# A change to a kernel

A Trainium2 kernel in raw Bass. Each change is traced through the code before it is run; then its result is given, and at the end why.

## The inputs

From the reference program:

~~~python
kernel_name = 'mk_adj_preln_d1_adj_r2_80d248'
_drawn_inputs = setup_inputs
def setup_inputs(seed: int=0):
    np.random.seed(seed)
    _w = jnp.asarray
    def _rec_inputs():
        import jax
        import jax.numpy as jnp
        _gk = jax.random.key(seed)
        x = -0.0004776 + 1.001 * jax.random.normal(jax.random.fold_in(_gk, 1), (1354, 512), jnp.float32)
        _a = jax.random.bernoulli(jax.random.fold_in(_gk, 2), 0.00590842, (1354, 1354))
        _a = jnp.logical_or(_a, jnp.swapaxes(_a, -1, -2))
        _a = jnp.logical_or(_a, jnp.eye(1354, dtype=bool))
        _af = _a.astype(jnp.float32)
        adj = _af
        return (x, adj)
    x, adj = _rec_inputs()
    def _L0_gnn_setup():
        import jax, jax.numpy as jnp
        import numpy as np
        N, H, E, HEADS = (1500, 512, 10000, 8)
        DK = H // HEADS
        key = jax.random.key(seed)
        k1, k2, k3, k4 = jax.random.split(key, 4)
        inst_feature = jax.random.normal(k1, (N, H), dtype=jnp.float32)
        rel_pair_index = jax.random.randint(k2, (E, 2), 0, N, dtype=jnp.int64)
        agg = jnp.zeros((N, N), dtype=jnp.float32)
        agg = agg.at[rel_pair_index[:, 0], rel_pair_index[:, 1]].set(1.0)
        agg = agg.at[jnp.arange(N), jnp.arange(N)].set(1.0)
        std = float(np.sqrt(2.0 / (H + DK)))
        Wq = jax.random.normal(k3, (H, H), dtype=jnp.float32) * std
        Wk = jax.random.normal(k4, (H, H), dtype=jnp.float32) * std
        bq = jnp.zeros((H,), dtype=jnp.float32)
        bk = jnp.zeros((H,), dtype=jnp.float32)
        return {'inst_feature': inst_feature, 'aggregator_matrix': agg, 'rel_pair_index': rel_pair_index, 'Wq': Wq, 'bq': bq, 'Wk': Wk, 'bk': bk}
    _L0_gnn_all = _L0_gnn_setup()
    _L0_gnn_in = {k: v for k, v in _L0_gnn_all.items() if k in ('rel_pair_index', 'Wq', 'bq', 'Wk', 'bk')}
    del _L0_gnn_all
    return {'x': x, 'adj': adj, 'L0_gnn_rel_pair_index': _L0_gnn_in['rel_pair_index'], 'L0_gnn_Wq': _L0_gnn_in['Wq'], 'L0_gnn_bq': _L0_gnn_in['bq'], 'L0_gnn_Wk': _L0_gnn_in['Wk'], 'L0_gnn_bk': _L0_gnn_in['bk']}
def setup_inputs(seed=0):
    import zlib
    import numpy as np
    out = dict(_drawn_inputs(seed))
    spreads = {'L0_gnn_bq': (0.0, 0.8), 'L0_gnn_bk': (0.0, 0.8)}
    factors = {'L0_gnn_Wq': 8.0, 'L0_gnn_Wk': 8.0}
    for name, (base, spread) in spreads.items():
        noise = np.random.default_rng([zlib.crc32(name.encode()), seed]).standard_normal(out[name].shape)
        drawn = base * np.exp(spread * noise) if base else spread * noise
        out[name] = jnp.asarray(drawn.astype(out[name].dtype))
    for name, factor in factors.items():
        out[name] = (out[name] * factor).astype(out[name].dtype)
    return out
~~~

## The kernel

This version passes the check below. Parts that the changes do not touch are left out, as marked.

~~~python
def build(nc, x, adj, pairs, Wq, bq, Wk, bk, out, h_dram, ah_dram, pair_dram):
    import numpy as np
    import concourse.bass as bass
    from concourse import mybir
    from contextlib import ExitStack
    fp32, fp16, bf16, i32 = mybir.dt.float32, mybir.dt.float16, mybir.dt.bfloat16, mybir.dt.int32
    ALU, ACT, AX = mybir.AluOpType, mybir.ActivationFunctionType, mybir.AxisListType
    P = 128
    N, H = x.shape
    HEADS = 8
    DK = H // HEADS
    T = (N + P - 1) // P
    LAST = N - (T - 1) * P
    FULL = T - 1
    EVEN = LAST // 16 * 16
    CC = H // P
    E = pairs.shape[0]
    EP = P
    EC = (E + EP - 1) // EP
    EFULL = E // EP
    ELAST = E - EFULL * EP
    SLOTS = 128
    TOP = 8
    EPS = 1e-5
    DIAG = 1e-7
    SCALE = 1.0 / DK ** 0.5
    SPLIT = 2048.0
    W_SPLIT = 256.0
    W_SQUARES = 250.0 ** 2
    E0 = float(np.exp(np.float32(0.0) - np.float32(DIAG)))
    OWN_TERM = 2.0 ** -24
    assert E0 == 1.0 - OWN_TERM
    RADIX = 2048
    ROUND = 8388608.0
    NOWHERE = 1 << 22
    BIG = 1e38
    GROUPS = [(0, 2), (2, 5), (5, 8), (8, T)]
    ABUF, TBUF = 4, 3
    FIRST = 8
    PIECES = [(0, 1), (1, CC)]
    ACT_SPLITS = 9
    UNTESTED = 34
    TESTED = EFULL - UNTESTED
    OWN = 5
    CAP = OWN + 1
    BATCH = 4
    BATCHES = TESTED // BATCH
    TEST_TILE = 5
    TEST_FROM = 4
    FLIP0, FLIP1 = 7, 9
    EARLY = 3
    SPREAD_TILE = 6
    WHOLE = 12582912.0
    def rows(t):
        return P if t < FULL else LAST
    def pieces(t):
        return [(0, P)] if t < FULL else [(0, EVEN), (EVEN, LAST)]
    def flat(ap):
        return ap.rearrange("a b -> (a b)").rearrange("(n o) -> n o", o=1)
    def norm_parts(a, b):
        return [(a, b, P)] if b < T else [(a, FULL, P), (FULL, T, LAST)]
    ctx = ExitStack()
    with ctx:
        def sb(name, shape, dt=fp32):
            return ctx.enter_context(nc.sbuf_tensor(name, shape, dt))
        def pb(name, shape, dt=fp32):
            return ctx.enter_context(nc.psum_tensor(name, shape, dt))
        def sem(name):
            return ctx.enter_context(nc.semaphore(name))
        pair_i = sb("pair_i", [EP, EC, 2], i32)
        pair_f = sb("pair_f", [EP, EC, 2])
        neg = sb("neg", [EP, EC, 2])
        inside = sb("inside", [EP, EC, 2])
        pair_in = sb("pair_in", [EP, EC, 2])
        pair_at = sb("pair_at", [EP, EC])
        pair_at_i = sb("pair_at_i", [EP, EC], i32)
        counts_pair = sb("counts_pair", [EP, EC])
        pair_code = sb("pair_code", [EP, EC])
        adj_at = sb("adj_at", [EP, UNTESTED + 1])
        hit_code = sb("hit_code", [EP, UNTESTED + 1 + CAP])
        hit_one = sb("hit_one", [EP, UNTESTED + 1 + CAP], fp16)
        hit_part = sb("hit_part", [EP, 1], fp16)
        class_near = sb("class_near", [EP, TESTED, 2])
        classes = sb("classes", [EP, 2, TESTED], fp16)
        class_rows = sb("class_rows", [2 * TESTED, EP], fp16)
        bit_scale = sb("bit_scale", [EP, TESTED], i32)
        bit_at = sb("bit_at", [EP, TESTED])
        cand_code = sb("cand_code", [EP, TESTED])
        cand_rest = sb("cand_rest", [EP, TESTED])
        cand_part = sb("cand_part", [EP, 1])
        cand_top = sb("cand_top", [EP, 2 * TOP])
        cand_near = sb("cand_near", [EP, 2 * TOP])
        cand_at = sb("cand_at", [EP, 2 * TOP])
        cand_at_i = sb("cand_at_i", [EP, 2 * TOP], i32)
        adj_cand = sb("adj_cand", [EP, CAP])
        more_pair = sb("more_pair", [EP, TOP, 2], fp16)
        more_part = sb("more_part", [EP, 1], fp16)
        more_slot = sb("more_slot", [EP, 2])
        more_at = sb("more_at", [EP, 1])
        more_at_i = sb("more_at_i", [EP, 1], i32)
        own_part = sb("own_part", [P, 1])
        top_code = sb("top_code", [EP, TOP])
        top_near = sb("top_near", [EP, TOP])
        top_pair = sb("top_pair", [EP, TOP, 2], fp16)
        hit_count = sb("hit_count", [EP, 3], fp16)
        col_less_row = sb("col_less_row", [P, P])
        slot_less_s = sb("slot_less_s", [P, TOP, SLOTS], fp16)
        ident = sb("ident", [P, P])
        ident16 = sb("ident16", [P, P], fp16)
        before16 = sb("before16", [P, P], fp16)
        ones16 = sb("ones16", [P, P], fp16)
        own_term = sb("own_term", [P, P], bf16)
        own_rows = sb("own_rows", [P, 1])
        after = sb("after", [P, P])
        ones = sb("ones", [P, P])
        head_mask = sb("head_mask", [P, 2, P])
        bias_in_col = sb("bias_in_col", [P, 2, CC])
        bias_scaled = sb("bias_scaled", [P, 2, CC])
        xt = sb("xt", [P, T, H])
        ht = sb("ht", [P, T, H])
        h_parts = sb("h_parts", [P, T, 2, H], fp16)
        h_hi, h_lo = h_parts[:, :, 0, :], h_parts[:, :, 1, :]
        stats = sb("stats", [P, T, 6])
        mv = sb("mv", [P, T, 2])
        var_eps = sb("var_eps", [P, T])
        std = sb("std", [P, T])
        rstd = sb("rstd", [P, T])
        nmr = sb("nmr", [P, T])
        w_space = sb("w_space", [P, 4 * CC * H])
        late = w_space[:, 0:2 * CC * H].rearrange("p (k h) -> p k h", h=H)
        w_parts = w_space[:, 2 * CC * H:4 * CC * H].bitcast(fp16).rearrange("p (n s o c e) -> p n s o c e", n=2, s=2, o=CC, e=P)
        space16 = w_space[:, :].bitcast(fp16)
        a_flip = space16[:, 0:(FLIP1 - FLIP0) * T * P].rearrange("p (k j i) -> p k j i", j=T, i=P)
        onehot = space16[:, 0:2 * TESTED * P].rearrange("p (e i) -> p e i", i=P)
        at = 2 * TESTED * P
        any_row = space16[:, at:at + N]
        at += N
        power = space16[:, at:at + T * P].rearrange("p (c i) -> p c i", i=P)
        at += T * P
        packed = space16[:, at:at + P]
        at += P
        assert at <= 8 * CC * H
        w_square = sb("w_square", [P, CC])
        w_total = sb("w_total", [P, 1])
        wide_w = sb("wide_w", [P, 1])
        a_space = sb("a_space", [P, ABUF * N])
        a_raw = a_space[:, 0:ABUF * N].rearrange("p (k n) -> p k n", k=ABUF)
        w_raw = a_space[:, 0:2 * CC * H].rearrange("p (n o c) -> p n o c", n=2, o=CC)
        a16 = sb("a16", [P, T, N], fp16)
        w16 = a16[:].rearrange("p t n -> p (t n)")[:, 0:4 * CC * H].rearrange("p (s n k) -> p n s k", n=2, s=2)
        def w16_tiles(n, half):
            return ((2 * half + n + 1) * CC * H + N - 1) // N
        a_t = sb("a_t", [P, TBUF, T, P], fp16)
        def turned(t):
            return t if t < FLIP0 else t - (FLIP1 - FLIP0)
        ah = sb("ah", [P, T, H])
        count = sb("count", [P, T])
# ... lines 158 to 283 left out
        a_turned = sem("a_turned")
        a_t_kept = sem("a_t_kept")
        a_flipped = [sem(f"a_flipped{t}") for t in range(FLIP0, FLIP1)]
        ah_done = sem("ah_done")
        ah_kept = sem("ah_kept")
# ... lines 289 to 335 left out
        MARKS = 2 * TESTED * P
        marks = pair_dram[MARKS:MARKS + P * T, :]
        x_tiles = x[0:FULL * P, :].rearrange("(t p) c -> p t c", p=P)
        h_tiles = h_dram[0:FULL * P, :].rearrange("(t p) c -> p t c", p=P)
        d_zero = sem("d_zero")
        d_cleared = sem("d_cleared")
# ... lines 342 to 371 left out
        d_entered = sem("d_entered")
        k_t = a16[:, 2:2 + 2 * CC, :].rearrange("p t n -> p (t n)").bitcast(fp32).rearrange("p (o n) -> p o n", o=CC)
        planes = xt[:].rearrange("p t c -> p (t c)")[:, 0:4 * N].rearrange("p (k n) -> p k n", k=4)
        upper, lower, z, acc = (planes[:, k, :] for k in range(4))
        adj_rows, work, col_less_p = (a_raw[:, k, :] for k in range(3))
        pair_rows, zeros = a16[:, 0, :], a16[:, 1, :]
        parts_rows, x_rows = parts_sub, x_sub
        parts_rows_flat = parts_rows[:].rearrange("p s c -> p (s c)")
# ... lines 380 to 384 left out
        SA = 1024
# ... lines 386 to 397 left out
        def over_row_tiles(engine, body):
            with engine.Fori(0, FULL) as t:
                body(t, t * P)
            body(FULL, N - P)
        def over_flag(engine):
            engine.wait_ge(over_taken, 1)
            return engine.value_load(over_i[0:1, 0:1], min_val=0, max_val=1)
        def all_entered(engine):
            engine.drain().then_inc(d_entered, 1)
            engine.wait_ge(d_entered, 5)
        def dense_sync(sp, flag):
            with sp.If(flag > 0):
                all_entered(sp)
                sp.wait_ge(rows_written, 16)
                sp.wait_ge(d_zero, 1)
                with sp.Fori(0, FULL) as t:
                    sp.dma_start(pair_grid[bass.ts(t, P), :], zeros).then_inc(d_cleared, 16)
                sp.dma_start(pair_grid[FULL * P:N, :], zeros[0:LAST, :]).then_inc(d_cleared, 16)
                with nc.allow_non_contiguous_dma("4 values per partition"):
                    for n, b in enumerate((bq, bk)):
# ... lines 418 to 420 left out
                def keys(t, r0):
                    sp.dma_start(parts_rows_flat, h_dram[bass.ds(r0, P), :]).then_inc(k_in, 16)
                    sp.wait_ge(k_turned, t + 1)
                    sp.sem_inc(d_next, 1)
                def tile(t, r0):
                    sp.dma_start(adj_rows, adj[bass.ds(r0, P), :]).then_inc(d_in, 16)
                    sp.dma_start(pair_rows, pair_grid[bass.ds(r0, P), :]).then_inc(d_in, 16)
                    sp.dma_start(parts_rows_flat, h_dram[bass.ds(r0, P), :]).then_inc(d_in, 16)
                    sp.dma_start(x_rows[:], x[bass.ds(r0, P), :]).then_inc(d_in, 16)
                    sp.wait_ge(d_y_ready, t + 1)
                    sp.dma_start(out[bass.ds(r0, P), :], y[:]).then_inc(d_stored, 16)
                    sp.wait_ge(d_stored, t * 16 + 16)
                    sp.sem_inc(d_next, 1)
# ... lines 434 to 436 left out
        def dense_gpsimd(pool, flag):
            with pool.If(flag > 0):
                all_entered(pool)
                nc.gpsimd.iota(col_less_p, [[1, N]], base=0, channel_multiplier=-1,
                               allow_small_or_imprecise_dtypes=True).then_inc(d_iota, 1)
                pool.wait_ge(d_cleared, 16 * T)
                with pool.Fori(0, EC) as c:
                    pool.wait_ge(d_col, c + 1)
                    pool.sem_inc(d_col_seen, 1)
                    pool.indirect_dma_start(pair_dram, bass.IndirectOffsetOnAxis(ap=one_at[:], axis=0), one16[:], None,
                                            bounds_check=N * N - 1, oob_is_err=False).then_inc(d_scattered, 16)
                    pool.wait_ge(d_scattered, c * 16 + 16)
# ... lines 449 to 455 left out
                def keys(t, r0):
                    act.wait_ge(k_turned, t + 1)
                    nc.scalar.activation(h_rows_t, p_w[0][:].rearrange("p (c s) -> p c s", c=CC),
                                         ACT.Copy, scale=1.0 / SPLIT).then_inc(k_h_kept, 1)
                    act.wait_ge(kt_done, t + 1)
                    for o in range(CC):
                        ins = nc.scalar.activation(k_t[:, o, bass.ds(r0, P)], p_w[1][:, o * P:(o + 1) * P],
                                                   ACT.Identity, bias=bias_col[:, 1, o:o + 1])
                    ins.then_inc(kt_kept, 1)
# ... lines 465 to 487 left out
                def turn():
                    for c in range(CC):
                        for half in range(2):
                            ins = nc.tensor.matmul(p_w[0][:, c * P:(c + 1) * P], parts_rows[:, half, c * P:(c + 1) * P],
                                                   ident16[:], start=(half == 0), stop=(half == 1))
                    return ins
                def project(n):
                    for o in range(CC):
                        for c in range(CC):
                            ins = nc.tensor.matmul(p_w[1][:, o * P:(o + 1) * P], w_t[:, n, c, o * P:(o + 1) * P],
                                                   h_rows_t[:, c, :], start=(c == 0), stop=(c == CC - 1))
                    return ins
                def keys(t, r0):
                    pe.wait_ge(k_in, t * 16 + 16)
                    turn().then_inc(k_turned, 1)
                    pe.wait_ge(k_h_kept, t + 1)
                    project(1).then_inc(kt_done, 1)
                    pe.wait_ge(kt_kept, t + 1)
# ... lines 506 to 542 left out
        def dense_vector(dve, flag):
            V = nc.vector
            STEPS = 9 + 5 * HEADS
            with dve.If(flag > 0):
                all_entered(dve)
                def chain(base):
                    count = [0]
                    def then_wait(ins):
                        count[0] += 1
                        ins.then_inc(d_step, 1)
                        dve.wait_ge(d_step, base + count[0])
                    return then_wait, count
# ... lines 555 to 610 left out
        def _(sp):
# ... lines 612 to 615 left out
            for g, (a, b) in enumerate(GROUPS):
                full = min(b, FULL)
                sp.dma_start(xt[:, a:full, :], x_tiles[:, a:full, :]).then_inc(x_in[g], 16)
                if b == T:
                    for i0, i1 in pieces(FULL):
                        sp.dma_start(xt[i0:i1, FULL, :], x[FULL * P + i0:FULL * P + i1, :]).then_inc(x_in[g], 16)
            def load_a(t):
                if t >= ABUF:
                    sp.wait_ge(a_masked, t - ABUF + 1)
                for i0, i1 in pieces(t):
                    sp.dma_start(a_raw[i0:i1, t % ABUF, :], adj[t * P + i0:t * P + i1, :]).then_inc(a_in[t % ABUF], 16)
# ... lines 627 to 630 left out
            with nc.allow_non_contiguous_dma("one value per row"):
                sp.dma_start(diag[:, 0:FULL], own[0:FULL * P, :].rearrange("(t p) o -> p (t o)", p=P)).then_inc(diag_in, 16)
                sp.dma_start(diag[0:LAST, FULL:T], own[FULL * P:N, :]).then_inc(diag_in, 16)
            def spread(n):
                a, b = n * TESTED, (n + 1) * TESTED
                sp.dma_start(onehot[:, a:b, :].rearrange("p e i -> p (e i)"),
                             pair_dram[a * P:b * P, :].rearrange("(o n) i -> o (n i)", o=1).broadcast_to(
                                 [P, TESTED * P])).then_inc(class_spread[n], 16)
# ... lines 639 to 644 left out
            def store_features(g):
                a, b = GROUPS[g]
                sp.wait_ge(h_split, b)
                full = min(b, FULL)
                sp.dma_start(h_tiles[:, a:full, :],
                             h_parts[:, a:full, :, :].rearrange("p t s c -> p t (s c)")).then_inc(h_stored, 16)
                if b == T:
                    for i0, i1 in pieces(FULL):
                        sp.dma_start(h_dram[FULL * P + i0:FULL * P + i1, :],
                                     h_parts[i0:i1, FULL, :, :].rearrange("p s c -> p (s c)")).then_inc(h_stored, 16)
            store_features(0)
            store_features(1)
# ... lines 657 to 664 left out
            def turn_w(s, ready):
                for n in range(2):
                    sp.wait_ge(ready, n + 1)
                    sp.dma_start(w_parts[:, n, s, :, :, :].rearrange("p o c e -> p (o c) e"), w16[:, n, s, :],
                                 transpose=True).then_inc(w_turned[n], 16)
            def store_sums(u):
                sp.wait_ge(ah_kept, u + 1)
                for i0, i1 in pieces(u):
                    sp.dma_start(ah_rows[u * P + i0:u * P + i1, :],
                                 ah[i0:i1, u, :]).then_inc(ah_stored, 16)
            def store_rows(u):
                sp.wait_ge(o_ready, u + 1)
                for i0, i1 in pieces(u):
                    sp.dma_start(out[u * P + i0:u * P + i1, :], xt[i0:i1, u, :]).then_inc(o_stored, 16)
            sp.wait_ge(bits_done, 1)
            for t in range(FLIP0, FLIP1):
                sp.dma_start(a_flip[:, t - FLIP0, :, :],
                             a16[:].rearrange("p t n -> p (t n)")[:, t * N:t * N + T * P],
                             transpose=True).then_inc(a_flipped[t - FLIP0], 16)
            for u in range(5):
                store_sums(u)
# ... lines 686 to 715 left out
            def one_value_each(dst, at):
                return pool.indirect_dma_start(dst, None, flat(adj), bass.IndirectOffsetOnAxis(ap=at, axis=0))
# ... lines 718 to 754 left out
        def _(act):
            def high_w(n):
                nc.scalar.activation(w16[:, n, 0, :], w_raw[:, n, :, :].rearrange("p o c -> p (o c)"), ACT.Copy,
                                     scale=W_SPLIT).then_inc(w_high, 1)
            def square_w(m):
                if m >= 2:
                    act.wait_ge(w_squared, m - 1)
                nc.scalar.activation(hs_t[:, m % 2, :, :, :].rearrange("p c s e -> p (c s e)"),
                                     w_raw[:].rearrange("p n o c -> p (n o c)")[:, m * 2 * H:(m + 1) * 2 * H],
                                     ACT.Square, accum_out=w_square[:, m:m + 1]).then_inc(w_squared, 1)
            act.wait_ge(zero_ready, 1)
            nc.scalar.activation(warm[:], zero_w[:], ACT.Sqrt)
            def deviations(g):
                act.wait_ge(var_ready, g + 1)
                for u, v, r in norm_parts(*GROUPS[g]):
                    last = nc.scalar.activation(std[0:r, u:v], var_eps[0:r, u:v], ACT.Sqrt)
                last.then_inc(std_ready, 1)
            def features(g, a, b):
                act.wait_ge(x_in[g], 48 if GROUPS[g][1] == T else 16)
                act.wait_ge(norm_ready, g + 1)
                for t in range(a, b):
                    r = rows(t)
                    nc.scalar.activation(ht[0:r, t, :], xt[0:r, t, :], ACT.Relu, bias=nmr[0:r, t:t + 1],
                                         scale=rstd[0:r, t:t + 1]).then_inc(h_ready, 1)
            def high_parts(t0, t1):
                for t in range(t0, t1):
                    act.wait_ge(h_ready, t + 1)
                    nc.scalar.activation(h_hi[:, t, :], ht[:, t, :], ACT.Copy, scale=SPLIT).then_inc(h_hi_ready, 1)
            def keep_a(t):
                r = rows(t)
                act.wait_ge(a_turned, turned(t) + 1)
                if t >= TBUF:
                    act.wait_ge(ah_done, t - TBUF + 1)
                nc.scalar.activation(a_t[:, t % TBUF, 0:FULL, 0:r],
                                     p_tr[:, 0:FULL * P].rearrange("p (j i) -> p j i", i=P)[:, :, 0:r], ACT.Copy)
                nc.scalar.activation(a_t[0:LAST, t % TBUF, FULL, 0:r],
                                     p_tr[0:LAST, FULL * P:FULL * P + r], ACT.Copy).then_inc(a_t_kept, 1)
            def count_a(t):
                r = rows(t)
                act.wait_ge(a_masked, t + 1)
                if t >= 1:
                    act.wait_ge(a_counted, t)
                nc.scalar.activation(count_junk[0:r, :], a16[0:r, t, :], ACT.Copy,
                                     accum_out=count[0:r, t:t + 1]).then_inc(a_counted, 1)
            def keep_ah(t):
                r = rows(t)
                act.wait_ge(ah_done, t + 1)
                nc.scalar.activation(ah[0:r, t, :], p_sums[t][0:r, :], ACT.Copy,
                                     scale=1.0 / SPLIT).then_inc(ah_kept, 1)
            def keep_hs(n):
                for m, (a, b) in enumerate(PIECES):
                    act.wait_ge(hs_turned, 2 * n + m + 1)
                    nc.scalar.activation(hs_t[:, n, a:b, :, :], p_turn[m], ACT.Copy).then_inc(hs_kept, 1)
            def powers():
                act.wait_ge(ident_ready, 1)
                for c in range(T):
                    last = nc.scalar.activation(power[:, c, :], ident16[:], ACT.Copy, scale=float(1 << c))
                last.then_inc(power_ready, 1)
            act.wait_ge(class_turned, 1)
            nc.scalar.activation(class_rows[:], p_class, ACT.Copy).then_inc(class_kept, 1)
            act.wait_ge(class_kept, 1)
            act.dma_start(pair_dram[0:2 * TESTED * P, :].rearrange("(e i) o -> e (i o)", i=P),
                          class_rows[:]).then_inc(class_stored, 16)
            deviations(0)
            features(0, 0, 2)
            high_parts(0, 2)
            deviations(1)
            features(1, 2, 5)
            high_parts(2, 4)
            high_parts(4, 5)
            keep_a(0)
            deviations(2)
            features(2, 5, 7)
            keep_a(1)
            features(2, 7, 8)
            high_parts(5, 8)
            deviations(3)
            keep_a(2)
            features(3, 8, 9)
            high_parts(8, ACT_SPLITS)
            features(3, 9, T)
            count_a(0)
            count_a(1)
            keep_ah(0)
            keep_a(3)
            keep_ah(1)
            keep_ah(2)
            keep_a(4)
            powers()
            count_a(2)
            keep_ah(3)
            keep_a(5)
            count_a(3)
            count_a(4)
            keep_ah(4)
            keep_a(6)
            for u in range(5, T):
                count_a(u)
            act.wait_ge(w_in, 32)
            act.wait_ge(any_ready, T - 1)
            act.wait_ge(a_counted, T)
            act.wait_ge(a_turned, w16_tiles(1, 0))
            high_w(0)
            keep_ah(5)
            high_w(1)
            square_w(0)
            square_w(1)
            keep_ah(6)
            square_w(2)
            square_w(3)
            keep_ah(7)
            keep_a(9)
            keep_ah(8)
            keep_a(10)
            nc.scalar.activation(warm[:], zero_w[:], ACT.Exp)
            keep_ah(9)
            keep_hs(0)
            keep_hs(1)
            keep_ah(10)
            act.wait_ge(q_done, 1)
            act.wait_ge(consts, 1)
            for o in range(CC):
                ins = nc.scalar.activation(q_s[:, o, :], p_q[:, o, :], ACT.Identity, bias=bias_scaled[:, 0, o:o + 1],
                                           scale=SCALE / (SPLIT * W_SPLIT) ** 2)
            ins.then_inc(q_kept, 1)
            act.wait_ge(expo_ready, 1)
            nc.scalar.activation(ex[:], expo[:], ACT.Exp, scale=-1.0).then_inc(ex_ready, 1)
            flag = over_flag(act)
            act.wait_ge(got_ah, 16)
            act.wait_ge(wts_ready, 1)
            for n in range(2):
                cols = slice(n * H // 2, (n + 1) * H // 2)
                nc.scalar.activation(n_row[:, cols], ah_sub[:, cols], ACT.Copy,
                                     scale=wts[:, 0:1]).then_inc(n_row_ready, 1)
            dense_scalar(act, flag)
        @block.tensor
        def _(pe):
            def turn_a(t):
                r = rows(t)
                pe.wait_ge(a_masked, t + 1)
                if t >= 1:
                    pe.wait_ge(a_t_kept, turned(t))
                for j in range(T):
                    last = nc.tensor.transpose(p_tr[0:rows(j), j * P:j * P + r],
                                               a16[0:r, t, j * P:j * P + rows(j)], ident16[0:r, 0:r])
                last.then_inc(a_turned, 1)
            products = [(j, half) for j in range(T) for half in (h_hi, h_lo)]
            def sum_neighbours(t, first, end):
                r = rows(t)
                if first == 0 < end:
                    pe.wait_ge(h_split, t + 1)
                    nc.tensor.matmul(p_sums[t][0:r, :], own_term[0:r, 0:r], h_hi[0:r, t, :], start=True, stop=False)
                for n in range(first, end):
                    j, half = products[n]
                    if t < EARLY and half is h_hi:
                        pe.wait_ge(h_split, j + 1)
                    last = nc.tensor.matmul(p_sums[t][0:r, :], (a_flip[:, t - FLIP0] if FLIP0 <= t < FLIP1 else a_t[:, t % TBUF])[0:rows(j), j, 0:r],
                                            half[0:rows(j), j, :], start=False, stop=(n == 2 * T - 1))
                if first < end == 2 * T:
                    last.then_inc(ah_done, 1)
            pe.wait_ge(ident_ready, 2)
            pe.wait_ge(classes_ready, 1)
            nc.tensor.transpose(p_class, classes[:].rearrange("p n e -> p (n e)"), ident16[:]).then_inc(class_turned, 1)
            def pack_any():
                pe.wait_ge(power_ready, 1)
                pe.wait_ge(any_ready, T - 1)
                for c in range(T):
                    last = nc.tensor.matmul(p_packed[:, 0:rows(c)], power[:, c, :], any_row[:, c * P:c * P + rows(c)],
                                            start=(c == 0), stop=(c == T - 1))
                last.then_inc(packed_done, 1)
            def test(b):
                if b >= 2:
                    pe.wait_ge(test_picked, b - 1)
                nc.tensor.matmul(p_w[b % 2][:], packed, onehot[:, b * BATCH:(b + 1) * BATCH, :], start=True,
                                 stop=True).then_inc(test_done, 1)
            def bits(b):
                pe.wait_ge(test_picked, b + 1)
                for c in range(b * BATCH, (b + 1) * BATCH):
                    last = nc.tensor.matmul(p_bits[:, c:c + 1], onehot[:, TESTED + c, :], ones16[:, 0:1], start=True,
                                            stop=True)
                if b == BATCHES - 1:
                    last.then_inc(bits_done, 1)
            def start_with_others():
                pe.wait_ge(same_ready, 1)
                pe.wait_ge(hs_kept, 4)
                for n in range(2):
                    nc.tensor.matmul(p_srow[n][:, :].rearrange("p (h e) -> p h e", e=P), ident16[:],
                                     other_row16[:].rearrange("p (o e) -> p o e", o=1).broadcast_to([P, HEADS // 2, P]),
                                     start=True, stop=False)
            def turn_parts(n, parts):
                for m, (a, b) in enumerate(PIECES):
                    if n:
                        pe.wait_ge(hs_kept, m + 1)
                    for c in range(a, b):
                        for half in range(2):
                            last = nc.tensor.transpose(p_turn[m][:, c - a, half, :], parts[:, half, c * P:(c + 1) * P],
                                                       ident16[:])
                    last.then_inc(hs_turned, 1)
            def project(dst, n, o0, o1, m):
                for c in range(*PIECES[m]):
                    if c == PIECES[m][0]:
                        pe.wait_ge(hs_kept, 2 * n + m + 1)
                    for o in range(o0, o1):
                        for w_half, h_half in ((0, 0), (0, 1), (1, 0)):
                            last = nc.tensor.matmul(
                                dst[:, o - o0, :], w_parts[:, n, w_half, o, c, :],
                                hs_t[:, n, c, h_half, :],
                                start=(c == 0 and o == o0 and w_half == 0 and h_half == 0),
                                stop=(c == CC - 1 and o == o1 - 1 and w_half == 1))
                return last
            def busy(count):
                for n in range(count):
                    nc.tensor.matmul(p_w[1][:], ones16[:], ones16[:].rearrange("p (o e) -> p o e", o=1).broadcast_to(
                        [P, CC, P]), start=True, stop=True)
            def add_pairs(dst, pairs):
                for s in range(TOP):
                    last = nc.tensor.matmul(dst, at_slot[:, s, :], pairs[:, s, :], start=(s == 0), stop=(s == TOP - 1))
                return last
            def add_slots():
                add_pairs(p_slot, top_pair).then_inc(slots_done, 1)
                for n in range(2):
                    for s in range(TOP):
                        last = nc.tensor.matmul(p_rows[:, n * P:(n + 1) * P],
                                                top_pair[:, s, n:n + 1].broadcast_to([EP, P]),
                                                at_slot[:, s, :], start=(s == 0), stop=(s == TOP - 1))
                last.then_inc(rows_done, 1)
            pe.wait_ge(h_ready, 2)
            busy(8)
            turn_a(0)
            busy(9)
            pe.wait_ge(a_t_kept, 1)
            sum_neighbours(0, 0, 4)
            turn_a(1)
            sum_neighbours(0, 4, 10)
            pe.wait_ge(a_t_kept, 2)
            turn_a(2)
            sum_neighbours(1, 0, 10)
            sum_neighbours(0, 10, 16)
            pe.wait_ge(a_t_kept, 3)
            sum_neighbours(2, 0, 10)
            sum_neighbours(1, 10, 16)
            sum_neighbours(2, 10, 16)
            turn_a(3)
            for t in range(EARLY):
                sum_neighbours(t, 16, 2 * T)
            for t in range(EARLY, T - 2):
                if FLIP0 <= t < FLIP1:
                    pe.wait_ge(a_flipped[t - FLIP0], 16)
                else:
                    pe.wait_ge(a_t_kept, turned(t) + 1)
                if not FLIP0 <= t + 1 < FLIP1:
                    turn_a(t + 1)
                pe.wait_ge(ah_kept, t - 1)
                if t == TEST_TILE:
                    sum_neighbours(t, 0, TEST_FROM)
                    pack_any()
                    pe.wait_ge(packed_ready, 1)
                    pe.wait_ge(onehots_ready, 1)
                    for b in range(BATCHES):
                        test(b)
                        sum_neighbours(t, TEST_FROM + b, TEST_FROM + b + 1)
                        if b >= 2:
                            bits(b - 2)
                    bits(BATCHES - 2)
                    bits(BATCHES - 1)
                    sum_neighbours(t, TEST_FROM + BATCHES, 2 * T)
                elif t == TEST_TILE + 1:
                    sum_neighbours(t, 0, 18)
                    pe.wait_ge(more_counted, 1)
                    nc.tensor.matmul(p_more_base, before16[0:EP, :], more_part[:], start=True,
                                     stop=True).then_inc(more_based, 1)
                    sum_neighbours(t, 18, 2 * T)
                elif t == TEST_TILE + 2:
                    sum_neighbours(t, 0, 6)
                    pe.wait_ge(more_placed, 1)
                    add_pairs(p_more, more_pair).then_inc(more_slotted, 1)
                    sum_neighbours(t, 6, 2 * T)
                elif t == TEST_TILE + 3:
                    sum_neighbours(t, 0, 18)
                    pe.wait_ge(counts_ready, 1)
                    nc.tensor.matmul(p_base, before16[0:EP, :], hit_part[:], start=True,
                                     stop=True).then_inc(base_done, 1)
                    sum_neighbours(t, 18, 2 * T)
                else:
                    sum_neighbours(t, 0, 2 * T)
            t = T - 2
            pe.wait_ge(a_t_kept, turned(t) + 1)
            turn_a(t + 1)
            pe.wait_ge(ah_kept, t - 1)
            sum_neighbours(t, 0, 4)
            pe.wait_ge(tops_ready, 1)
            pe.wait_ge(onehot_ready, 1)
            add_slots()
            sum_neighbours(t, 4, 2 * T)
            t = T - 1
            pe.wait_ge(a_t_kept, turned(t) + 1)
            pe.wait_ge(ah_kept, t - 1)
            sum_neighbours(t, 0, 3)
            pe.wait_ge(codes_compared, 1)
            pe.wait_ge(over_ready, 1)
            nc.tensor.matmul(p_over, ones16[0:EP, :], hit_count[:], start=True,
                             stop=True).then_inc(over_done, 1)
            sum_neighbours(t, 3, 9)
            pe.wait_ge(over_taken, 1)
            pe.wait_ge(got_sub, 16)
            turn_parts(0, parts_sub)
            sum_neighbours(t, 9, 13)
            pe.wait_ge(w_turned[0], 32)
            project(p_q, 0, 0, CC, 0)
            pe.wait_ge(got_obj, 16)
            turn_parts(1, parts_obj)
            sum_neighbours(t, 13, 2 * T)
            project(p_q, 0, 0, CC, 1).then_inc(q_done, 1)
            start_with_others()
            pe.wait_ge(w_turned[1], 32)
            for n in range(2):
                if n:
                    pe.wait_ge(q_kept, 1)
                for m in range(2):
                    last = project(p_k[n], 1, n * CC // 2, (n + 1) * CC // 2, m)
                last.then_inc(k_done, 1)
            for n in range(2):
                pe.wait_ge(prod_ready, n + 1)
                for h in range(2):
                    last = nc.tensor.matmul(
                        p_srow[n][:, :].rearrange("p (o h e) -> p o h e", h=2, e=P)[:, :, h, :],
                        head_mask[:, h, :], prod[:, n * CC // 2:(n + 1) * CC // 2, :], start=False, stop=(h == 1))
                last.then_inc(srow_done, 1)
            for o in range(CC):
                last = nc.tensor.matmul(p_score[:, 2 * o:2 * o + 2], prod[:, o, :], head_mask[:, :, 0],
                                        start=True, stop=True)
            last.then_inc(score_done, 1)
            pe.wait_ge(ew_ready, 1)
            nc.tensor.matmul(p_sum, same_row_once[:], ew[:], start=True, stop=True).then_inc(sum_done, 1)
            pe.wait_ge(got_x, 16)
            nc.tensor.matmul(p_y, ident[:], x_sub, start=True, stop=False)
            flag = over_flag(pe)
            pe.wait_ge(h_obj_ready, 1)
            pe.wait_ge(v_ready, 1)
            nc.tensor.matmul(p_y, same_row_w[:], h_obj, start=False, stop=True).then_inc(y_done, 1)
            dense_tensor(pe, flag)
        @block.vector
        def _(dve):
            V = nc.vector
            steps = [0]
            def then_wait(ins):
                steps[0] += 1
                ins.then_inc(dve_step, 1)
                dve.wait_ge(dve_step, steps[0])
            V.memset(pair_i[:, EFULL, :], 2 * N).then_inc(column_filled, 1)
            V.memset(zero_w[:], 0.0).then_inc(zero_ready, 1)
            V.memset(ones16[:], 1.0)
            V.memset(ones[:], 1.0)
            V.memset(adj_at[:, UNTESTED:UNTESTED + 1], 0.0)
            V.memset(slot_mark[:], 0.0)
            V.memset(diag[:], 1.0).then_inc(diag_set, 1)
            def places(a, b):
                then_wait(V.tensor_scalar(neg[:, a:b, :], pair_i[:, a:b, :], 0.0, float(N), ALU.is_lt, ALU.mult))
                then_wait(V.tensor_tensor(pair_f[:, a:b, :], pair_i[:, a:b, :], neg[:, a:b, :], ALU.add))
                then_wait(V.tensor_scalar(pair_in[:, a:b, :], pair_f[:, a:b, :], 0.0, float(N - 1), ALU.max, ALU.min))
                V.scalar_tensor_tensor(out=pair_at_i[:, a:b], in0=pair_in[:, a:b, 0], scalar=float(N),
                                       in1=pair_in[:, a:b, 1], op0=ALU.mult, op1=ALU.add).then_inc(at_ready, 1)
            dve.wait_ge(pairs_in, 16)
            places(0, FIRST)
            dve.wait_ge(last_pairs_in, 16)
            places(FIRST, EC)
            dve.wait_ge(iotas, 1)
            V.tensor_scalar(ident16[:], col_less_row[:], 0.0, None, ALU.is_equal).then_inc(ident_ready, 1)
            V.tensor_scalar(own_term[:], col_less_row[:], 0.0, OWN_TERM, ALU.is_equal, ALU.mult).then_inc(ident_ready, 1)
            tested_pairs = pair_in[:, UNTESTED:EFULL, :]
            then_wait(V.tensor_scalar(class_near[:], tested_pairs, 0.5, 1.0 / P, ALU.add, ALU.mult))
            then_wait(V.tensor_scalar(class_near[:], class_near[:], -0.5, WHOLE, ALU.add, ALU.add))
            then_wait(V.tensor_scalar(class_near[:], class_near[:], -WHOLE, None, ALU.add))
            V.scalar_tensor_tensor(out=classes[:].rearrange("p n e -> p e n"), in0=class_near[:], scalar=float(-P),
                                   in1=tested_pairs, op0=ALU.mult, op1=ALU.add).then_inc(classes_ready, 1)
            def constants():
                V.tensor_scalar(after[:], col_less_row[:], 0.0, None, ALU.is_lt)
                V.tensor_scalar(ident[:], col_less_row[:], 0.0, None, ALU.is_equal)
                dve.wait_ge(bias_in, 32)
                V.tensor_scalar(bias_scaled[:, 0, :], bias_in_col[:, 0, :], SCALE / (SPLIT * W_SPLIT), None, ALU.mult)
                V.tensor_scalar(bias_scaled[:, 1, :], bias_in_col[:, 1, :], SPLIT * W_SPLIT, None, ALU.mult)
                then_wait(V.memset(head_mask[:], 0.0))
                V.memset(head_mask[0:DK, 0, :], 1.0)
                V.memset(head_mask[DK:P, 1, :], 1.0).then_inc(consts, 1)
            def one_hots(n, first, end):
                a, b = n * TESTED + first, n * TESTED + end
                dve.wait_ge(class_spread[n], 16)
                dve.wait_ge(iotas, 3)
                V.tensor_scalar(onehot[:, a:b, :], onehot[:, a:b, :], own_part[:], None,
                                ALU.is_equal).then_inc(onehots_ready, 1)
            def any_neighbour(t):
                r = rows(t)
                if t >= 2:
                    dve.wait_ge(any_ready, t - 1)
                V.tensor_tensor(any_row[0:r, :], a16[0:r, t, :], a16[0:r, 0, :] if t == 1 else any_row[0:r, :],
                                ALU.max).then_inc(any_ready, 1)
            def pick(b):
                dve.wait_ge(test_done, b + 1)
                picked = onehot[:, TESTED + b * BATCH:TESTED + (b + 1) * BATCH, :].rearrange("p e i -> p (e i)")
                V.tensor_tensor(picked, p_w[b % 2][:], picked, ALU.mult).then_inc(test_picked, 1)
            def candidates():
                own_code = pair_code[:, UNTESTED:EFULL]
                dve.wait_ge(bits_done, 1)
                then_wait(V.tensor_tensor(bit_at[:], p_bits, bit_scale[:].bitcast(fp32), ALU.mult))
                then_wait(V.tensor_scalar(cand_rest[:], bit_at[:], 1.0 / (4 * RADIX) - 0.5, WHOLE, ALU.add, ALU.add))
                then_wait(V.scalar_tensor_tensor(out=bit_at[:], in0=cand_rest[:], scalar=-WHOLE, in1=bit_at[:],
                                                 op0=ALU.add, op1=ALU.subtract))
                then_wait(V.scalar_tensor_tensor(out=cand_code[:], in0=bit_at[:], scalar=-0.5, in1=own_code,
                                                 op0=ALU.is_le, op1=ALU.mult))
                then_wait(V.max(cand_top[:, 0:TOP], cand_code[:]))
                then_wait(V.tensor_scalar(cand_near[:, 0:TOP], cand_top[:, 0:TOP], 1.0 / RADIX, ROUND - 0.5, ALU.mult,
                                          ALU.add))
                then_wait(V.tensor_scalar(cand_at[:, 0:TOP], cand_near[:, 0:TOP], -ROUND, float(N - RADIX), ALU.add,
                                          ALU.mult))
                then_wait(V.scalar_tensor_tensor(out=cand_at[:, 0:TOP], in0=cand_at[:, 0:TOP], scalar=float(-N - 1),
                                                 in1=cand_top[:, 0:TOP], op0=ALU.add, op1=ALU.add))
                V.tensor_scalar(cand_at_i[:, 0:TOP], cand_at[:, 0:TOP], 0.0, None, ALU.max).then_inc(cand_ready, 1)
            def more_candidates():
                more = slice(OWN, OWN + TOP)
                then_wait(V.match_replace(out=cand_rest[:], in_to_replace=cand_top[:, 0:TOP], in_values=cand_code[:],
                                          imm_value=0.0))
                then_wait(V.max(cand_top[:, TOP:2 * TOP], cand_rest[:]))
                V.scalar_tensor_tensor(out=cand_at[:, more], in0=cand_top[:, more], scalar=0.5, in1=ones[:, more],
                                       op0=ALU.is_gt, op1=ALU.mult, accum_out=more_part[:]).then_inc(more_counted, 1)
                then_wait(V.tensor_scalar(cand_near[:, more], cand_top[:, more], 1.0 / RADIX, ROUND - 0.5, ALU.mult,
                                          ALU.add))
                V.scalar_tensor_tensor(out=cand_rest[:], in0=bit_at[:], scalar=-0.5, in1=counts_pair[:, UNTESTED:EFULL],
                                       op0=ALU.is_le, op1=ALU.mult, accum_out=cand_part[:])
                then_wait(V.tensor_scalar(more_pair[:, :, 0], cand_near[:, more], -ROUND, 0.0, ALU.add, ALU.max))
                V.scalar_tensor_tensor(out=more_pair[:, :, 1], in0=more_pair[:, :, 0], scalar=float(-RADIX),
                                       in1=cand_top[:, more], op0=ALU.mult, op1=ALU.add)
            def one_hot(base, s0, s1):
                return V.tensor_scalar(at_slot[:, s0:s1, :], slot_less_s[0:EP, s0:s1, :], base[0:EP, :], None,
                                       ALU.is_equal)
            def place_more():
                dve.wait_ge(more_based, 1)
                dve.wait_ge(iotas, 2)
                one_hot(p_more_base, 0, TOP).then_inc(more_placed, 1)
            def gather_more():
                dve.wait_ge(more_slotted, 1)
                then_wait(V.tensor_copy(more_slot[:], p_more))
                then_wait(V.scalar_tensor_tensor(out=more_at[:], in0=more_slot[:, 0:1], scalar=float(N),
                                                 in1=more_slot[:, 1:2], op0=ALU.mult, op1=ALU.add))
                V.tensor_scalar(more_at_i[:], more_at[:], float(-N - 1), 0.0, ALU.add, ALU.max).then_inc(more_ready, 1)
                V.scalar_tensor_tensor(out=cand_top[:, OWN:CAP], in0=more_slot[:, 0:1], scalar=float(RADIX),
                                       in1=more_slot[:, 1:2], op0=ALU.mult, op1=ALU.add)
            def codes():
                V.tensor_scalar(bit_scale[:], class_near[:, :, 1], float(-(1 << 23)), float(126 << 23), ALU.mult,
                                ALU.add)
                V.scalar_tensor_tensor(out=pair_at[:], in0=pair_in[:, :, 0], scalar=float(N), in1=pair_in[:, :, 1],
                                       op0=ALU.mult, op1=ALU.add)
                then_wait(V.tensor_tensor(inside[:], pair_f[:], pair_in[:], ALU.is_equal))
                then_wait(V.tensor_tensor(counts_pair[:], inside[:, :, 0], inside[:, :, 1], ALU.mult))
                then_wait(V.tensor_tensor(pair_code[:], pair_f[:, :, 0], pair_f[:, :, 1], ALU.not_equal))
                then_wait(V.tensor_tensor(counts_pair[:], counts_pair[:], pair_code[:], ALU.mult))
                then_wait(V.scalar_tensor_tensor(out=pair_code[:], in0=pair_in[:, :, 0], scalar=float(RADIX),
# ... lines 1211 to 1228 left out
            def scales(g):
                parts = norm_parts(*GROUPS[g])
                dve.wait_ge(std_ready, g + 1)
                for u, v, r in parts:
                    last = V.reciprocal(rstd[0:r, u:v], std[0:r, u:v])
                then_wait(last)
                for u, v, r in parts:
                    last = V.scalar_tensor_tensor(out=nmr[0:r, u:v], in0=mv[0:r, u:v, 0], scalar=-1.0,
                                                  in1=rstd[0:r, u:v], op0=ALU.mult, op1=ALU.mult)
                last.then_inc(norm_ready, 1)
            def split(a, b):
                for t in range(a, b):
                    r = rows(t)
                    if t < ACT_SPLITS:
                        dve.wait_ge(h_hi_ready, t + 1)
                    else:
                        dve.wait_ge(h_ready, t + 1)
                        then_wait(V.tensor_scalar(h_hi[0:r, t, :], ht[0:r, t, :], SPLIT, None, ALU.mult))
                    V.scalar_tensor_tensor(out=h_lo[0:r, t, :], in0=ht[0:r, t, :], scalar=SPLIT,
                                           in1=h_hi[0:r, t, :], op0=ALU.mult, op1=ALU.subtract).then_inc(h_split, 1)
            def mask(t):
                r = rows(t)
                dve.wait_ge(a_in[t % ABUF], 16 * (t // ABUF + len(pieces(t))))
                V.tensor_scalar(a16[0:r, t, :], a_raw[0:r, t % ABUF, :], 1.0, None, ALU.is_equal).then_inc(a_masked, 1)
            def low_w(n):
                dve.wait_ge(w_high, n + 1)
                dve.wait_ge(a_turned, w16_tiles(n, 1))
                V.scalar_tensor_tensor(out=w16[:, n, 1, :], in0=w_raw[:, n, :, :].rearrange("p o c -> p (o c)"),
                                       scalar=W_SPLIT, in1=w16[:, n, 0, :], op0=ALU.mult,
                                       op1=ALU.subtract).then_inc(w_low, 1)
# ... lines 1259 to 1281 left out
            def plain_rows(t):
                r = rows(t)
                dve.wait_ge(ah_kept, t + 1)
                V.scalar_tensor_tensor(out=xt[0:r, t, :], in0=ah[0:r, t, :],
                                       scalar=w_nbr[0:r, t:t + 1], in1=xt[0:r, t, :],
                                       op0=ALU.mult, op1=ALU.add).then_inc(o_ready, 1)
# ... lines 1288 to 1346 left out
            def hits(got, n, places, values, codes):
                dve.wait_ge(got, 16 * n)
                return V.scalar_tensor_tensor(out=hit_code[:, places], in0=values, scalar=1.0, in1=codes,
                                              op0=ALU.is_equal, op1=ALU.mult)
# ... lines 1351 to 1475 left out
_INS = ['x', 'adj', 'L0_gnn_rel_pair_index', 'L0_gnn_Wq', 'L0_gnn_bq', 'L0_gnn_Wk', 'L0_gnn_bk']
_OUT_NAMES = ['out_0_dram']
def kernel(**inputs):
# ... lines 1479 to 1484 left out
    for name in _INS:
        a = _np.ascontiguousarray(inputs[name])
        arrays[f"in_{name}_dram"] = a
        args.append(nc.dram_tensor(f"in_{name}_dram", a.shape, _mybir.dt.from_np(a.dtype), kind="ExternalInput").ap())
    n, h = inputs['x'].shape
    f32, f16 = _mybir.dt.float32, _mybir.dt.float16
    args.append(nc.dram_tensor("out_0_dram", (n, h), f32, kind="ExternalOutput").ap())
    args.append(nc.dram_tensor("h_dram", (n, 2 * h), f16).ap())
    args.append(nc.dram_tensor("ah_dram", (n, h + 1), f32).ap())
    args.append(nc.dram_tensor("pair_dram", (n * n, 1), f16).ap())
# ... lines 1495 to 1498 left out
~~~

## The check

Each version is built for the chip and then run in the instruction-level simulator with its race detector on. The run must end, and the outputs must be finite and agree with the reference within bounds. A version can fail by a data race, a semaphore race, a deadlock, NaN or inf, wrong values, a read of memory that it has not written, or a refusal by the build. The simulator fills memory that was never written with NaN and refuses most reads of bytes that still belong to an earlier tile.

## Change 1, to the kernel above

~~~diff
--- before.py
+++ after.py
@@ -47,7 +47,7 @@
     BATCHES = TESTED // BATCH
     TEST_TILE = 5
     TEST_FROM = 4
-    FLIP0, FLIP1 = 7, 9
+    FLIP0, FLIP1 = 7, 10
     EARLY = 3
     SPREAD_TILE = 6
     WHOLE = 12582912.0
@@ -863,7 +863,6 @@
             square_w(2)
             square_w(3)
             keep_ah(7)
-            keep_a(9)
             keep_ah(8)
             keep_a(10)
             nc.scalar.activation(warm[:], zero_w[:], ACT.Exp)
@@ -1038,7 +1037,7 @@
                 else:
                     sum_neighbours(t, 0, 2 * T)
             t = T - 2
-            pe.wait_ge(a_t_kept, turned(t) + 1)
+            pe.wait_ge(a_flipped[t - FLIP0], 16)
             turn_a(t + 1)
             pe.wait_ge(ah_kept, t - 1)
             sum_neighbours(t, 0, 4)
@@ -1107,6 +1106,7 @@
             V.memset(ones[:], 1.0)
             V.memset(adj_at[:, UNTESTED:UNTESTED + 1], 0.0)
             V.memset(slot_mark[:], 0.0)
+            V.memset(a16[EVEN:P, FULL, 0:T * P - N], 0.0)
             V.memset(diag[:], 1.0).then_inc(diag_set, 1)
             def places(a, b):
                 then_wait(V.tensor_scalar(neg[:, a:b, :], pair_i[:, a:b, :], 0.0, float(N), ALU.is_lt, ALU.mult))
~~~

### Trace

1. The diff by hunk.
 - `FLIP0, FLIP1 = 7, 10`: touches `a_flip` (now 3 tiles), the list `a_flipped` (3 semaphores), `turned`, the SP transpose loop, the `sum_neighbours` operand and the `turn_a` test.
 - ACT loses `keep_a(9)`: one wait on `a_turned`, one on `ah_done`, one `a_t_kept` increment.
 - PE at t=9 waits `a_flipped[2]` instead of `a_t_kept`.
 - DVE gains a memset of `a16[64:128, 10, 0:54]`.

2. Sizes: N=1354, T=11, FULL=10, LAST=74, EVEN=64, T*P-N=54, TESTED=44. `a_flip` grows from 2816 to 3*1408=4224 fp16 columns. `onehot` holds 11264, `any_row` starts at 11264, and `w_parts` starts at fp16 column 8192. The new tile, 2816..4223, thus lies in the first half of `onehot` and clear of `any_row`, `power`, `packed` and `w_parts`. `w_space` itself does not grow.

3. Does the third transpose overwrite one-hots in use? SP runs `sp.wait_ge(bits_done, 1)` first. That increment follows every `test(b)` and `bits(b)` on PE, whose matmuls complete in program order. Closed by that wait.

4. Source of the third transpose: flat columns 9*1354=12186 to 13594. The last 54 belong to tile 10, columns 0..53. `mask(10)` writes rows 0..73 only; rows 74..127 would be unwritten without the memset. The memset covers 64..127, so all 128 rows are written. The end 13594 is below 14894, in bounds.

5. Order of those writes: does the memset destroy mask data in rows 64..73? It precedes `mask(10)` on DVE, a strict FIFO, with many `then_wait` steps between. `mask(10)` is read by `any_neighbour(10)`, whose increment satisfies `pe.wait_ge(any_ready, T - 1)` in `pack_any`; that leads to `bits_done`. The transpose therefore sees both. The memset is fp16 in SBUF, starts at partition 64 and spans 64: legal.

6. Is tile 9 still intact when transposed? `w16` covers 8192 elements, 6.05 tiles, thus tiles 0..6. Tiles 9 and 10 are untouched. In the result, j=10 is read at `[0:rows(j)]` = 0..73, tile 9's columns 1280..1353; the foreign columns land in partitions 74..127 and are not read. Values correct.

7. Transpose legality: fp16, 128 partitions, SBUF destination, SP queue. The destination offset 5632 bytes is a multiple of 32. All transposes printed are on SP, one stream, so the corruption of two streams named by the Trainium skill (DMA: Bandwidth & Descriptors) does not arise.

8. Counts. `turned(10)`=7. `turn_a` covers 0..6 and 10: 8 increments of `a_turned`. `w16_tiles(1, 1)` = 9545//1354 = 7, reached after `turn_a(6)`. `keep_a(10)` waits `a_turned` 8 and `ah_done` 8, after `keep_ah(8)` waited 9. `turn_a(10)` waits `a_t_kept` 7, given by `keep_a(0..6)`, so `p_tr` is free.

9. PE loop: t=6 and t=7 skip a turn as before; t=8 now also skips `turn_a(9)` and waits `a_flipped[1]`. t=9 waits `a_flipped[2]`, turns 10, waits `ah_kept` 8 (`keep_ah(7)`), sums. t=10 waits `a_t_kept` 8, which `keep_a(10)` gives once `ah_done` is 9 from tile 8. No cycle: neither side waits for tile 9 first.

10. `a_t` slots: tile 10 uses slot 1, last held by tile 4; `ah_done` 8 is far past it. Closed.

11. The longer lifetime of `a_flip`. It aliases `late`, fp32 0..4095 in 512-wide planes. Tile 9's copy is fp32 1408..2111: planes 2 (tail), 3 and 64 words of 4. It is read until `sum_neighbours(9, 4, 22)`, which comes after `add_slots()`. Formerly `slots_done` implied every `a_flip` read was finished; now 18 products remain, reading j=2..10, from fp32 1536 on. A gather launched from the slots into plane 3 or 4 would be unordered with them. Which tensors sit in those planes, and the pool waits before the gathers, are in left-out lines. Nothing printed places a write there, so this stays open.

12. Does the later SP work stall? `store_sums(0..4)` follow one extra transpose; `ah_kept` needs nothing from them. Closed.

13. Weighing: counters, source bytes and values close by steps 4 to 9. The riskiest access is the read of `a_flip` tile 9 after `add_slots()`; its bytes are written under `a_flipped[2]`, which PE waits on, but their reuse as `late` is undecided by printed lines. The forecast is a pass, with a data race on `late` as the main alternative.

Verdict before the run: it passes the check (chance of passing: 64 in 100).

### Result

The version passed the check. It also gave the right result on a Trainium2 chip.

## Why change 1 passed

A near version read memory that it had not written, or went out of bounds:

~~~text
RuntimeError: Attempt to read data for sbuf tensor a16 (id: 69) accessed memory that's partially uninitialized
~~~

From that version to this one:

~~~diff
--- before.py
+++ after.py
@@ -1107,4 +1107,5 @@
             V.memset(adj_at[:, UNTESTED:UNTESTED + 1], 0.0)
             V.memset(slot_mark[:], 0.0)
+            V.memset(a16[EVEN:P, FULL, 0:T * P - N], 0.0)
             V.memset(diag[:], 1.0).then_inc(diag_set, 1)
             def places(a, b):
~~~

The place where it could most easily have broken is the source of the third transpose. For t=9 SP reads `a16` flat columns 9\*1354=12186 up to 12186+1408=13594. Tile 10 begins at 13540, so the last 54 columns are `a16[:, FULL, 0:54]`. `mask(10)` writes only rows 0..73 there, because LAST=74, while the transpose reads all 128 rows. Tiles 7 and 8 spill only into tiles 8 and 9, which have 128 written rows.

The line that keeps it right is `V.memset(a16[EVEN:P, FULL, 0:T * P - N], 0.0)`, covering rows 64..127. It stands ahead of the masking on DVE, and SP transposes only after `bits_done`, which PE reaches through `pe.wait_ge(any_ready, T - 1)`.

The near version differs by that line alone and stopped with `sbuf tensor a16` "partially uninitialized". The message names no instruction, but among the printed lines the tile 9 transpose is the only one that reads rows 74..127 of tile 10; `turn_a`, `count_a` and `any_neighbour` stop at row 73. The rule comes from the message and the check: every byte that a DMA transpose reads must have been written. The values do not matter to the result: the foreign columns land in partitions 74..127 of j=10, and `[0:rows(j)]` reads 0..73. What the near version would do on a chip is not run.

The trace in hindsight. The forecast was right. Step 4 decided it, with step 5 for the order and step 6 for the foreign columns; steps 8 and 9 close the counters: 8 increments of `a_turned`, `a_t_kept` 7 then 8. Step 11 rested on left-out lines: tile 9's copy at fp32 1408..2111 is still read by 18 products after `add_slots()`, and which tensors sit in the planes of `late` is not printed. The simulator found no race there and the chip gave the right result. The printed lines still do not show which wait or plane layout separates the two, and one right chip run does not prove an order.

To carry over. When another tile is added to a whole-block DMA transpose that reads a flattened buffer past the tile's own columns, check which rows of the next tile the spill reads and who writes them, above all where the next tile is the short last one. That the foreign columns are discarded downstream does not help, because the transpose has already read them.
